# Quantised graph layer, two top-p attention steps, final normalisation

A Trainium2 kernel in raw Bass, and a series of changes to it. Each change is traced through the code, then its result is given.

Layer 0 quantises the input and weights, multiplies by the adjacency, normalises each of the 16 tiles, and splits the result into two float16 parts for accurate products. Two attention steps follow, ordered by `step_order`: PE forms logits in the `LB` banks, ACT copies and exponentiates them into `E`, and DVE finds a top-p threshold for four tiles at a time. The search brackets the threshold in rows of `g4` and falls back to a bisection in `general` when a row stays unresolved. `r_tiles` adds the adjacency term and `a_tiles` applies the thresholded attention. Five hand-written queues are ordered by counting semaphores, and `Chain` counts DVE instructions on `c_dve` so that dependent steps wait for earlier ones.

## The inputs

The reference program's inputs, by name, type and shape:

~~~text
x: float32 [2048, 512]
adj: float32 [2048, 2048]
L0_gnn_adj_scaling_factor: float32 []
L0_gnn_weight: float32 [512, 512]
L0_gnn_wgt_alpha: float32 []
L0_gnn_act_alpha: float32 []
L0_gnn_act_alpha2: float32 []
L1_gnn_W1: float32 [512, 64]
L1_gnn_W2: float32 [64, 64]
L1_gnn_W3: float32 [512, 64]
L1_gnn_U1_0: float32 [512, 512]
L1_gnn_U1_1: float32 [512, 512]
L1_gnn_U2_0: float32 [512, 512]
L1_gnn_U2_1: float32 [512, 512]
L1_gnn_gamma: float32 [512]
L1_gnn_beta: float32 [512]
~~~

## The kernel

This version passes the check below. Parts that the changes do not touch are left out, as marked.

~~~python
import numpy as np
import concourse.bass as bass
from concourse import mybir
from contextlib import ExitStack
F32, F16, I32 = mybir.dt.float32, mybir.dt.float16, mybir.dt.int32
ALU, ACT, AX = mybir.AluOpType, mybir.ActivationFunctionType, mybir.AxisListType
P = 128
N, D, DA = 2048, 512, 64
T = N // P
KC = D // P
G = 4
NG = T // G
CH = 512
NC = N // CH
ROUND = 12582912.0
EPS = 1e-5
SX, SW, SA, SV = 2.0 ** 10, 2.0 ** 8, 2.0 ** 10, 2.0 ** 8
LOG_SE = 13 * float(np.log(2.0))
E_TOP = 8200.0
TOP_P = 0.9
Z_P, PHI_P = 1.2816, 0.1755
SEARCH = (8, 8)
BISECT = 42
SLACK = 3.0
R_FIRST = 8
class Chain:
    def __init__(self, eng, sem, base=0):
        self.eng, self.sem, self.base, self.n = eng, sem, base, 0
    def __call__(self, ins, behind=0):
        self.n += 1
        ins.then_inc(self.sem, 1)
        self.eng.wait_ge(self.sem, self.base + self.n - behind)
def build(nc, x, adjT, scal, w, W1T, W2, W3, U10, U11, U20, U21, gamma, beta, out, FORCE=False):
    ctx = ExitStack()
    with ctx:
        def sb(name, shape, dt):
            return ctx.enter_context(nc.sbuf_tensor(name, shape, dt))
        def bank(name):
            return ctx.enter_context(nc.psum_tensor(name, [P, CH], F32))
        def sem(name):
            return ctx.enter_context(nc.semaphore(name))
        def dram(name, shape, dt):
            return nc.dram_tensor(name, shape, dt, kind="Internal").ap()
# ... lines 44 to 51 left out
        XR = sb("XR", [P, T, 2, D], F16)
        VR = sb("VR", [P, T, 2, D], F16)
        x_all = XR[:, :, :, :].rearrange("p t h d -> p t (h d)").bitcast(F32)
        E = sb("E", [P, 2 * G, N], F32)
# ... lines 56 to 58 left out
        EC = sb("EC", [P, 2, 2, CH], F16)
        ET = sb("ET", [P, 2, T, P], F16)
        AT = sb("AT", [P, 2, T, P], F16)
        WS = sb("WS", [P, N], F32)
        UW = sb("UW", [P, KC, 2, D], F16)
        WPK = sb("WPK", [P, KC, 2, 2, P], F16)
        gam = sb("gam", [P, D], F32)
        bet = sb("bet", [P, D], F32)
        XF = sb("XF", [P, D], F32)
        XHL = sb("XHL", [P, 2, D], F16)
        XT = sb("XT", [P, 2, KC, P], F16)
        PKf = sb("PKf", [P, 2 * P], F32)
        UO = sb("UO", [P, D], F32)
        RT = sb("RT", [P, D], F32)
        VHL = sb("VHL", [P, 2, D], F16)
        AD = sb("AD", [P, D], F32)
# ... lines 75 to 78 left out
        mean_w = sb("mean_w", [P, P], F32)
        sc = sb("sc", [P, 32], F32)
        mv = sb("mv", [P, T, 2], F32)
        st6 = sb("st6", [P, 4, 6], F32)
        rstd = sb("rstd", [P, T], F32)
        powc = sb("powc", [P, 2, T], F32)
        rinv = sb("rinv", [P, T], F32)
        rden = sb("rden", [P, 2 * G], F32)
        ls = sb("ls", [P, 2 * G, NC], F32)
        lq = sb("lq", [P, 2 * G, NC], F32)
        tot = sb("tot", [P, 2 * G], F32)
        nmx = sb("nmx", [P, 2 * G], F32)
        g4 = sb("g4", [P, 32, G], F32)
        gi2 = sb("gi2", [P, 4, G], I32)
        WSQ = sb("WSQ", [P, D], mybir.dt.bfloat16)
# ... lines 94 to 100 left out
        ZT = Khl[:, 0, 0:2 * D].bitcast(F32)
        XO = Khl[:, 0, 2 * D:4 * D].bitcast(F32)
# ... lines 103 to 115 left out
        LB = [bank("LB0"), bank("LB1")]
        TB = [bank("TB0"), bank("TB1")]
        AB, RB, XB, UB = bank("AB"), bank("RB"), bank("XB"), bank("UB")
# ... lines 119 to 127 left out
            s_pk, s_pkc, s_pklo = [sem(n) for n in (
                "s_xf", "s_xh", "s_xl", "s_xout", "s_xT", "s_xTc", "s_u", "s_ue", "s_uout",
                "s_v", "s_ve", "s_vh", "s_vl", "s_vout", "s_pk", "s_pkc", "s_pklo")]
        s_lf, s_lfree, s_lc, s_max, s_exp, s_gvar, s_gsig, s_lnu, s_u0, s_unres, s_any, s_kept = [
            sem(n) for n in ("s_lf", "s_lfree", "s_lc", "s_max", "s_exp", "s_gvar", "s_gsig", "s_lnu",
                             "s_u0", "s_unres", "s_any", "s_kept")]
        s_eh, s_el, s_ecfree, s_tf, s_tfree, s_et, s_a = [sem(n) for n in (
            "s_eh", "s_el", "s_ecfree", "s_tf", "s_tfree", "s_et", "s_a")]
        s_atin, s_adin, s_r, s_re, s_rsum, s_rout, s_xr, s_vr, s_u21in = [sem(n) for n in (
            "s_atin", "s_adin", "s_r", "s_re", "s_rsum", "s_rout", "s_xr", "s_vr", "s_u21in")]
        s_fin, s_y, s_fsum, s_fmean, s_fsq, s_frs, s_fn, s_res, s_out = [sem(n) for n in (
            "s_fin", "s_y", "s_fsum", "s_fmean", "s_fsq", "s_frs", "s_fn", "s_res", "s_out")]
        c_dve, c_act, c_pool = sem("c_dve"), sem("c_act"), sem("c_pool")
        block = ctx.enter_context(nc.Block())
        def weights_src(u):
            return u.rearrange("(k p) d -> p k d", p=P)
        def step_order(s, logits, r_tiles, a_tiles):
            logits(s, 0)
            r_tiles(s, 0, R_FIRST)
            for g in range(NG):
                if g + 1 < NG:
                    logits(s, g + 1)
                if g == NG - 1:
                    r_tiles(s, T - 2, 2)
                a_tiles(s, g)
                if g < NG - 1:
                    r_tiles(s, R_FIRST + 2 * g, 2)
        @block.sync
        def _(sp):
            sp.dma_start(w_raw, weights_src(w)).then_inc(s_win, 16)
            sp.dma_start(sc[:, 0:4], scal.partition_broadcast(P)).then_inc(s_scal, 16)
            sp.dma_start(x_all, x.rearrange("(t p) d -> p t d", p=P)).then_inc(s_xin, 16)
            sp.dma_start(w1t, W1T).then_inc(s_wsmall, 16)
# ... lines 161 to 173 left out
            def l0_stores(t):
                sp.wait_ge(s_x1, t + 1)
                sp.dma_start(x1_d[t], X1T).then_inc(s_x1out, 16)
            def x_store(n, t):
                sp.wait_ge(s_xl, n + 1)
                sp.wait_ge(s_xh, n + 1)
                sp.dma_start(x_parts[t], XHL[:, :, :]).then_inc(s_xout, 16)
            def post0_stores(t):
                x_store(t, t)
                sp.wait_ge(s_ue, t + 1)
                sp.dma_start(xu10_d[t], UO[:, :]).then_inc(s_uout, 16)
                sp.wait_ge(s_vl, t + 1)
                sp.dma_start(v_parts[t], VHL[:, :, :]).then_inc(s_vout, 16)
            def adj_in(t):
                sp.wait_ge(s_raw, 16 * t)
                sp.wait_ge(s_ah, t - 1)
                sp.wait_ge(s_al, t - 1)
                sp.dma_start(raw[:, t % 2, :], adjT[t]).then_inc(s_raw, 16)
            def at_out(t):
                sp.wait_ge(s_ah, t + 1)
                sp.wait_ge(s_al, t + 1)
                sp.dma_start(adj_parts[t], AT[:, :, :, :].rearrange("p h t c -> p h (t c)")).then_inc(s_atout, 16)
# ... lines 196 to 207 left out
            def logits(s, g):
                pass
            def r_tiles(s, t0, k):
                def at_in(t):
                    sp.wait_ge(s_r, t + s * T)
                    sp.dma_start(AT[:, :, :, :].rearrange("p h t c -> p h (t c)"), adj_parts[t]).then_inc(s_atin, 16)
                def ad_in(t):
                    sp.wait_ge(s_rsum, t + s * T)
                    sp.dma_start(AD[:, :], (z0_d if s else xu10_d)[t]).then_inc(s_adin, 16)
                def store(t):
                    if s == 0:
                        sp.wait_ge(s_vl, t + T + 1)
                        sp.dma_start(v_parts[t], VHL[:, :, :]).then_inc(s_vout, 16)
                    else:
                        sp.wait_ge(s_rsum, t + T + 1)
                        sp.dma_start(z1_d[t], RT[:, :]).then_inc(s_rout, 16)
# ... lines 224 to 264 left out
        def _(pool):
# ... lines 266 to 270 left out
            for m, v in ((ident, 1.0), (id_sa, SA), (id_sw, SW)):
                q.affine_select(out=m[:, :], in_=m[:, :], compare_op=ALU.not_equal, fill=v, base=0,
                                pattern=[[-1, P]], channel_multiplier=1).then_inc(s_ident, 1)
            q.memset(mean_w[:, :], 1.0 / P).then_inc(s_const, 1)
            q.memset(ones16[:, :], 1.0).then_inc(s_const, 1)
            q.memset(powc[:, 0, :], -0.5).then_inc(s_const, 1)
            q.memset(powc[:, 1, :], 0.5).then_inc(s_const, 1)
            q.memset(Plz[:, :], 0.0).then_inc(s_const, 1)
            pool.wait_ge(s_const, 4)
            pool.wait_ge(s_wvar, 1)
            q.tensor_tensor(sc[:, 11:12], sc[:, 10:11], powc[:, 0, 0:1], ALU.pow).then_inc(s_wscale, 1)
            pool.wait_ge(s_lnvar, 1)
            q.tensor_tensor(rstd[:, :], rstd[:, :], powc[:, 0, :], ALU.pow).then_inc(s_lnpow, 1)
            def x_lo(n):
                pool.wait_ge(s_xf, n + 1)
                pool.wait_ge(s_xh, n + 1)
                q.tensor_tensor(XHL[:, 1, :], XF[:, :], XHL[:, 0, :], ALU.subtract).then_inc(s_xl, 1)
            def pk_lo(n, s, t):
                i = bass.ts(t, P)
                pool.wait_ge(s_pkc, n + 1)
                pool.wait_ge(s_vl if s == 0 else s_xl, n + 1)
                q.tensor_tensor(Plz[0:DA, i], PKf[0:DA, 0:P], Phh[0:DA, i], ALU.subtract).then_inc(s_pklo, 1)
                pool.wait_ge(s_pklo, 2 * n + 1)
                q.tensor_tensor(Khl[DA:P, s, i], PKf[DA:P, P:2 * P], Khl[DA:P, s, i], ALU.subtract).then_inc(s_pklo, 1)
                pool.wait_ge(s_pklo, 2 * n + 2)
            def v_lo(m):
                pool.wait_ge(s_vh, m + 1)
                q.tensor_tensor(VHL[:, 1, :], RT[:, :], VHL[:, 0, :], ALU.subtract).then_inc(s_vl, 1)
            def l0(t):
                pool.wait_ge(s_var, t + 1)
                q.tensor_tensor(sc[:, 14:15], sc[:, 13:14], powc[:, 0, 0:1], ALU.pow).then_inc(s_pow, 1)
            l0(0)
            x_lo(0)
# ... lines 304 to 310 left out
            def any_row(gq):
                pool.wait_ge(s_unres, gq + 1)
                q.partition_all_reduce(flag[:, 1:2], flag[:, 0:1], P, bass.bass_isa.ReduceOp.max).then_inc(s_any, 1)
            def logits(s, g):
                if g:
                    any_row(s * NG + g - 1)
                pool.wait_ge(s_gvar, s * NG + g + 1)
                q.tensor_tensor(g4[:, 3, :], g4[:, 2, :], powc[:, 1, 0:G], ALU.pow).then_inc(s_gsig, 1)
            def r_tiles(s, t0, k):
                with pool.Fori(t0, t0 + k) as t:
                    r = t + s * T
                    pool.wait_ge(s_adin, 16 * r + 16)
                    pool.wait_ge(s_re, r + 1)
                    q.tensor_tensor(RT[:, :], RT[:, :], AD[:, :], ALU.add).then_inc(s_rsum, 1)
                    if s == 0:
                        v_lo(T + r)
            def a_tiles(s, g):
                with pool.Fori(g * G, g * G + G) as t:
                    qq = t + s * T
                    slot = t % (2 * G)
                    pool.wait_ge(s_kept, qq + 1)
                    for c in range(NC):
                        pool.wait_ge(s_eh, NC * qq + c + 1)
                        i = q.tensor_tensor(EC[:, c % 2, 1, :], E[:, slot, c * CH:(c + 1) * CH],
                                            EC[:, c % 2, 0, :], ALU.subtract)
# ... lines 336 to 370 left out
        def _(pe):
# ... lines 372 to 392 left out
            def adj_product(t):
                pe.wait_ge(s_ah, t + 1)
                pe.wait_ge(s_x1, t)
                for j in range(T):
                    mm(AB[:, :], AT[:, 0, j, :], sup[:, j, :], start=(j == 0), stop=False)
                    mm(LB[0][:, 0:1], AT[:, 0, j, :], ones16[:, :], start=(j == 0), stop=False)
                pe.wait_ge(s_al, t + 1)
                for j in range(T):
                    mm(AB[:, :], AT[:, 1, j, :], sup[:, j, :], start=False, stop=(j == T - 1))
                    i = mm(LB[0][:, 0:1], AT[:, 1, j, :], ones16[:, :], start=False, stop=(j == T - 1))
                i.then_inc(s_mm2, 1)
            def three(dst, hi, lo, whi, wlo, first=True, last=True):
                n = 0
                for a, b in ((hi, whi), (lo, whi), (hi, wlo)):
                    for k in range(KC):
                        i = mm(dst, a(k), b(k), start=(first and n == 0), stop=(last and n == 3 * KC - 1))
                        n += 1
                return i
            xh, xl = (lambda k: XT[:, 0, k, :]), (lambda k: XT[:, 1, k, :])
            def x_transposed(n):
                pe.wait_ge(s_xh, n + 1)
                pe.wait_ge(s_xl, n + 1)
                for h in range(2):
                    for k in range(KC):
                        i = tr(xb16[:, (h * KC + k) * P:(h * KC + k + 1) * P], XHL[:, h, k * P:(k + 1) * P], ident[:, :])
                i.then_inc(s_xT, 1)
                pe.wait_ge(s_xTc, n + 1)
            def pk_product(n):
                for w in range(2):
                    i = three(XB[:, w * P:(w + 1) * P], lambda k: WPK[:, k, w, 0, :], lambda k: WPK[:, k, w, 1, :], xh, xl)
                i.then_inc(s_pk, 1)
            def post0(n):
                pe.wait_ge(s_pkc, n)
                x_transposed(n)
                pe.wait_ge(s_ue, n)
                three(UB[:, :], xh, xl, lambda k: U10p[:, k, 0, :], lambda k: U10p[:, k, 1, :]).then_inc(s_u, 1)
                pe.wait_ge(s_ve, n)
                three(RB[:, :], xh, xl, lambda k: U11p[:, k, 0, :], lambda k: U11p[:, k, 1, :]).then_inc(s_v, 1)
                pk_product(n)
# ... lines 432 to 440 left out
            def logits(s, g):
                pe.wait_ge(s_pklo, 2 * T * (s + 1))
                with pe.Fori(g * G, g * G + G) as t:
                    for c in range(NC):
# ... lines 445 to 451 left out
                        else:
                            pe.wait_ge(s_lc, NC * t)
                        keys = Khl[:, s, c * CH:(c + 1) * CH]
                        mm(LB[c % 2][:, :], Phh[:, bass.ts(t, P)], keys, start=True, stop=False)
                        mm(LB[c % 2][:, :], Plz[:, bass.ts(t, P)], keys, start=False, stop=True).then_inc(s_lf, 1)
            def r_tiles(s, t0, k):
                pe.wait_ge(s_vr, 16 * (s + 1))
                with pe.Fori(t0, t0 + k) as t:
                    r = t + s * T
                    pe.wait_ge(s_atin, 16 * r + 16)
                    pe.wait_ge(s_re, r)
                    mm(RB[:, :], id_sa[:, :], VR[:, t, 0, :], start=True, stop=False)
                    mm(RB[:, :], id_sa[:, :], VR[:, t, 1, :], start=False, stop=False)
                    for j in range(T):
                        for a, b in ((0, 0), (0, 1), (1, 0)):
                            i = mm(RB[:, :], AT[:, a, j, :], VR[:, j, b, :], start=False, stop=(j == T - 1 and a == 1))
                    i.then_inc(s_r, 1)
            def a_tiles(s, g):
# ... lines 470 to 472 left out
                with pe.Fori(g * G, g * G + G) as t:
                    qq = t + s * T
                    n = qq + T
                    for c in range(NC):
                        m = NC * qq + c
                        pe.wait_ge(s_eh, m + 1)
                        if s or g or c >= 2:
                            pe.wait_ge(s_et, m - 1)
                        else:
                            pe.wait_ge(s_et, NC * qq)
                        pe.wait_ge(s_el, m + 1)
                        for h in range(2):
                            for b in range(CH // P):
                                i = tr(TB[c % 2][:, :].bitcast(F16)[:, (h * NC + b) * P:(h * NC + b + 1) * P],
                                       EC[:, c % 2, h, b * P:(b + 1) * P], ident[:, :])
                        i.then_inc(s_tf, 1)
                    pe.wait_ge(s_xf, n)
                    for c in range(NC):
                        pe.wait_ge(s_et, NC * qq + c + 1)
                        for b in range(CH // P):
                            j = c * (CH // P) + b
                            for x_, y_ in ((0, 0), (0, 1), (1, 0)):
                                i = mm(AB[:, :], ET[:, x_, j, :], XR[:, j, y_, :], start=(j == 0 and x_ == y_ == 0),
                                       stop=(j == T - 1 and x_ == 1))
                    i.then_inc(s_a, 1)
                    if s == 0:
                        pe.wait_ge(s_pkc, n)
# ... lines 500 to 511 left out
        def _(act):
            a = nc.scalar.activation
            for n in range(4):
                act.wait_ge(s_uin, 16 * (n + 1))
                dst = (U10p, U11p, UW, AT[:, :, :, :].rearrange("p h t c -> p (h t c)")
                       .rearrange("p (k h d) -> p k h d", k=KC, h=2))[n]
                a(dst[:, :, 0, :], u_raw, ACT.Copy, scale=SW).then_inc(s_upart_h, 1)
            with act.Fori(0, T) as t:
                act.wait_ge(s_xqT, t + 1)
                act.wait_ge(s_mm1, t)
                a(XT[:, 0, :, :].rearrange("p k c -> p (k c)"), xb16[:, 0:D], ACT.Copy).then_inc(s_xqTc, 1)
            def adj_hi(t):
                act.wait_ge(s_raw, 16 * t + 16)
                act.wait_ge(s_mm2, t)
                act.wait_ge(s_atout, 16 * t)
                a(AT[:, 0, :, :].rearrange("p t c -> p (t c)"), raw[:, t % 2, :], ACT.Copy, scale=SA).then_inc(s_ah, 1)
            def x_hi(n, stored):
                act.wait_ge(s_xf, n + 1)
                act.wait_ge(s_xT, n)
                act.wait_ge(s_xout, 16 * stored)
                a(XHL[:, 0, :], XF[:, :], ACT.Copy).then_inc(s_xh, 1)
            def x_transposed(n):
                act.wait_ge(s_xT, n + 1)
                a(XT[:, :, :, :].rearrange("p h k c -> p (h k c)"), xb16, ACT.Copy).then_inc(s_xTc, 1)
            def pk(n, s, t):
                act.wait_ge(s_pk, n + 1)
                act.wait_ge(s_pklo, 2 * n)
                a(PKf[:, :], XB[:, 0:2 * P], ACT.Copy, scale=SV / (SX * SW)).then_inc(c_act, 1)
                a(Phh[:, bass.ts(t, P)], XB[:, 0:P], ACT.Copy, scale=SV / (SX * SW)).then_inc(c_act, 1)
                a(Khl[:, s, bass.ts(t, P)], XB[:, P:2 * P], ACT.Copy, scale=SV / (SX * SW)).then_inc(s_pkc, 1)
            def v_hi(m, stored):
                act.wait_ge(s_vout, 16 * stored)
                a(VHL[:, 0, :], RT[:, :], ACT.Copy).then_inc(s_vh, 1)
            def post0(t):
                x_transposed(t)
                act.wait_ge(s_u, t + 1)
                act.wait_ge(s_uout, 16 * t)
                a(UO[:, :], UB[:, :], ACT.Copy, scale=SV / (SX * SW)).then_inc(s_ue, 1)
                act.wait_ge(s_v, t + 1)
                act.wait_ge(s_vl, t)
                a(RT[:, :], RB[:, :], ACT.Copy, scale=SV / (SX * SW)).then_inc(s_ve, 1)
                act.wait_ge(s_ve, t + 1)
                v_hi(t, t)
                pk(t, 0, t)
# ... lines 556 to 567 left out
            def logits(s, g):
# ... lines 569 to 571 left out
                for t in range(G):
                    qq, slot = gq * G + t, (gq % 2) * G + t
                    if gq >= 2:
                        act.wait_ge(s_el, NC * (qq - 2 * G + 1))
                    for c in range(NC):
                        act.wait_ge(s_lf, NC * qq + c + 1)
                        a(E[:, slot, c * CH:(c + 1) * CH], LB[c % 2][:, :], ACT.Copy, scale=1.0 / (SV * SV),
                          accum_out=ls[:, slot, c:c + 1]).then_inc(c_act, 1)
                        act.wait_ge(s_lc, NC * qq + c)
                        a(WSQ[:, :], LB[c % 2][:, :], ACT.Square, scale=1.0 / (SV * SV),
                          accum_out=lq[:, slot, c:c + 1]).then_inc(s_lc, 1)
                for t in range(G):
                    qq, slot = gq * G + t, (gq % 2) * G + t
                    act.wait_ge(s_max, qq + 1)
                    a(E[:, slot, :], E[:, slot, :], ACT.Exp, bias=nmx[:, slot:slot + 1],
                      accum_out=tot[:, slot:slot + 1]).then_inc(s_exp, 1)
                    if t == 1:
                        act.wait_ge(s_lnu, gq + 1)
                        a(u0[:, :], g4[:, 10, :], ACT.Exp).then_inc(s_u0, 1)
            def r_tiles(s, t0, k):
                with act.Fori(t0, t0 + k) as t:
                    r = t + s * T
                    act.wait_ge(s_r, r + 1)
                    if s == 0:
                        act.wait_ge(s_vl, r + T)
                    else:
                        act.wait_ge(s_vl, 2 * T)
                        act.wait_ge(s_rout, 16 * t)
                    a(RT[:, :], RB[:, :], ACT.Copy, scale=rinv[:, bass.ds(t, 1)]).then_inc(s_re, 1)
                    if s == 0:
                        act.wait_ge(s_rsum, r + 1)
                        v_hi(r + T, r + T)
            def a_tiles(s, g):
                with act.Fori(g * G, g * G + G) as t:
                    qq = t + s * T
                    n = qq + T
                    slot = t % (2 * G)
                    act.wait_ge(s_kept, qq + 1)
                    def split(c):
                        m = NC * qq + c
                        if s or g or c >= 2:
                            act.wait_ge(s_tf, m - 1)
                        else:
                            act.wait_ge(s_tf, NC * qq)
                        a(EC[:, c % 2, 0, :], E[:, slot, c * CH:(c + 1) * CH], ACT.Copy).then_inc(s_eh, 1)
                    def collect(c):
                        m = NC * qq + c
                        act.wait_ge(s_tf, m + 1)
                        act.wait_ge(s_a, qq)
                        b = CH // P
                        a(ET[:, :, c * b:(c + 1) * b, :],
                          TB[c % 2][:, :].bitcast(F16).rearrange("p (h b c) -> p h b c", h=2, b=b),
                          ACT.Copy).then_inc(s_et, 1)
                    split(0)
                    split(1)
                    for c in range(NC):
                        collect(c)
                        if c + 2 < NC:
                            split(c + 2)
                    act.wait_ge(s_a, qq + 1)
                    act.wait_ge(s_xl, n)
                    act.wait_ge(s_kept, qq + 1)
                    a(XF[:, :], AB[:, :], ACT.Copy, scale=rden[:, bass.ds(slot, 1)]).then_inc(s_xf, 1)
                    act.wait_ge(s_xf, n + 1)
                    act.wait_ge(s_xT, n)
                    act.wait_ge(s_xout, 16 * (n if s == 0 else 2 * T))
                    a(XHL[:, 0, :], XF[:, :], ACT.Copy).then_inc(s_xh, 1)
                    x_transposed(n)
                    act.wait_ge(s_u, n + 1)
                    if s == 0:
                        act.wait_ge(s_uout, 16 * n)
                        a(UO[:, :], UB[:, :], ACT.Copy, scale=SV / (SX * SW)).then_inc(s_ue, 1)
                        pk(n, 1, t)
                    else:
                        act.wait_ge(s_out, 16 * t)
                        a(UO[:, :], UB[:, :], ACT.Copy, scale=SV / (SX * SW)).then_inc(s_ue, 1)
                        act.wait_ge(s_y, t + 1)
                        a(WSQ[:, :], UO[:, :], ACT.Copy, accum_out=fst[:, 0:1]).then_inc(s_fsum, 1)
                        act.wait_ge(s_fmean, t + 1)
                        a(WSQ[:, :], UO[:, :], ACT.Square, bias=fst[:, 1:2], accum_out=fst[:, 2:3]).then_inc(s_fsq, 1)
                        act.wait_ge(s_frs, t + 1)
                        a(UO[:, :], UO[:, :], ACT.Identity, scale=fst[:, 4:5], bias=fst[:, 5:6]).then_inc(s_fn, 1)
            step_order(0, logits, r_tiles, a_tiles)
            step_order(1, logits, r_tiles, a_tiles)
        @block.vector
        def _(dve):
# ... lines 658 to 666 left out
            dve.wait_ge(s_scal, 16)
            v.tensor_copy(sc[:, 5:6], sc[:, 16:17]).then_inc(s_vmean, 1)
            dve.wait_ge(s_wstat, 1)
            NW = D * D
# ... lines 671 to 693 left out
            for wi in range(2):
                src = AD[:, wi * KC * DA:(wi + 1) * KC * DA].rearrange("p (k c) -> p k c", k=KC)
                for half in range(2):
                    c = slice(half * DA, (half + 1) * DA)
                    v.tensor_copy(WPK[:, :, wi, 0, c], src).then_inc(s_wpk, 1)
                    dve.wait_ge(s_wpk, 4 * wi + 2 * half + 1)
                    v.tensor_tensor(WPK[:, :, wi, 1, c], src, WPK[:, :, wi, 0, c], ALU.subtract).then_inc(s_wpk, 1)
            for n in range(4):
                dst = (U10p, U11p, UW, AT[:, :, :, :].rearrange("p h t c -> p (h t c)")
                       .rearrange("p (k h d) -> p k h d", k=KC, h=2))[n]
                dve.wait_ge(s_upart_h, n + 1)
                v.scalar_tensor_tensor(dst[:, :, 1, :], u_raw, SW, dst[:, :, 0, :], ALU.mult,
                                       ALU.subtract).then_inc(s_upart_l, 1)
            dve.wait_ge(s_lnpow, 1)
            base, per = ch.n, 6
            with dve.Fori(0, T) as t:
# ... lines 710 to 713 left out
                dve.wait_ge(s_xqT, t)
                v.tensor_scalar(xq, tmp, ROUND, ROUND, ALU.add, ALU.subtract).then_inc(s_xq, 1)
                dve.wait_ge(s_mm1, t + 1)
                ct(v.tensor_scalar(X1T, AB[:, :], sc[:, 22:23], sc[:, 23:24], ALU.mult, ALU.mult))
                ct(v.tensor_scalar(X1T, X1T, 0.0, sc[:, 21:22], ALU.max, ALU.mult))
                ct(v.tensor_scalar(X1T, X1T, 1.0, 15.0, ALU.min, ALU.mult))
                v.tensor_scalar(sup[:, t, :], X1T, ROUND, ROUND, ALU.add, ALU.subtract).then_inc(s_sup, 1)
                assert ct.n == per
            base += per * T
            def adj_lo(t):
                dve.wait_ge(s_ah, t + 1)
                v.scalar_tensor_tensor(AT[:, 1, :, :].rearrange("p t c -> p (t c)"), raw[:, t % 2, :], SA,
                                       AT[:, 0, :, :].rearrange("p t c -> p (t c)"), ALU.mult,
                                       ALU.subtract).then_inc(s_al, 1)
            per0 = 7
            def layer0(t):
                ct = Chain(dve, c_dve, t * per0 + base)
                adj_lo(t)
                dve.wait_ge(s_mm2, t + 1)
                dve.wait_ge(s_x1out, 16 * t)
                ct(v.tensor_scalar(sc[:, 25:26], LB[0][:, 0:1], 1.0 / SA, 1.0, ALU.mult, ALU.add))
                ct(v.tensor_scalar(sc[:, 25:26], sc[:, 25:26], 1e-12, SA, ALU.max, ALU.mult))
                ct(v.reciprocal(rinv[:, bass.ds(t, 1)], sc[:, 25:26]))
                v.scalar_tensor_tensor(X1T, AB[:, :], sc[:, 24:25], x_all[:, t, :], ALU.mult, ALU.add).then_inc(s_x1, 1)
                dve.wait_ge(s_x1, t + 1)
                ct(v.bn_stats(st6[:, 0, :], X1T))
                ct(v.bn_aggr(mv[:, 0, :], st6[:, 0, :]))
                v.tensor_scalar(sc[:, 13:14], mv[:, 0, 1:2], EPS, None, ALU.add).then_inc(s_var, 1)
                dve.wait_ge(s_pow, t + 1)
                dve.wait_ge(s_xl, t)
                ct(v.tensor_scalar(tmp, X1T, mv[:, 0, 0:1], sc[:, 14:15], ALU.subtract, ALU.mult))
                v.tensor_scalar(XF[:, :], tmp, 0.0, SX, ALU.max, ALU.mult).then_inc(s_xf, 1)
                assert ct.n == per0 - 1
            with dve.Fori(0, T) as t:
                layer0(t)
                v.tensor_copy(sc[:, 26:27], sc[:, 25:26]).then_inc(c_dve, 1)
            base += per0 * T
            MEAN, MSQ, VAR, SIG, LO, FLO, HI, FHI, U, F_, LNU, TGT, A1, A2, A3, A4, THR, NXT, BAD, DEN, C0 = range(21)
            def row(k):
                return g4[:, k, :]
            def pair(k):
                return g4[:, k:k + 2, :]
            junk = [WS[:, :].bitcast(mybir.dt.bfloat16)[:, h * N:(h + 1) * N] for h in range(2)]
            def s_of(e, t, k, op):
                return v.scalar_tensor_tensor(junk[t % 2], e, g4[:, k, t:t + 1], e, op, ALU.mult,
                                              accum_out=g4[:, F_, t:t + 1])
            def both(k):
                return g4[:, k:k + 1, :].broadcast_to([P, 2, G])
            def general(par):
                dr = lambda i: v.drain()
                v.memset(row(LO), 0.25)
                v.memset(row(HI), E_TOP)
                dr(0)
                with dve.Fori(0, BISECT):
                    v.tensor_tensor(row(U), row(LO), row(HI), ALU.add); dr(0)
                    v.tensor_scalar(row(U), row(U), 0.5, None, ALU.mult); dr(0)
                    for t in range(G):
                        s_of(E[:, par * G + t, :], t, U, ALU.is_ge); dr(0)
                    v.tensor_tensor(row(A1), row(F_), row(TGT), ALU.is_ge); dr(0)
                    v.tensor_tensor(row(A2), row(A1), row(U), ALU.mult); dr(0)
                    v.tensor_tensor(row(LO), row(LO), row(A2), ALU.max); dr(0)
                    v.scalar_tensor_tensor(row(A3), row(A1), 2 * E_TOP, row(U), ALU.mult, ALU.add); dr(0)
                    v.tensor_tensor(row(HI), row(HI), row(A3), ALU.min); dr(0)
                v.tensor_copy(row(THR), row(LO)); dr(0)
                for t in range(G):
                    s_of(E[:, par * G + t, :], t, THR, ALU.is_gt); dr(0)
                v.tensor_tensor(row(A1), row(TGT), row(F_), ALU.subtract); dr(0)
                v.reciprocal(row(A2), row(THR)); dr(0)
                v.tensor_tensor(row(A1), row(A1), row(A2), ALU.mult); dr(0)
                v.tensor_scalar(row(A1), row(A1), 1.0, None, ALU.add); dr(0)
                c16 = WS[:, :].bitcast(F16)
                cnt = [c16[:, 0:N], c16[:, N:2 * N]]
# ... lines 786 to 795 left out
                    v.scalar_tensor_tensor(cnt[k], e, thr, cnt[k], ALU.is_equal, ALU.mult); dr(0)
                    v.scalar_tensor_tensor(e, cnt[k], 1.0, e, ALU.is_lt, ALU.mult); dr(0)
            def group(gq, par, ct):
                tiles = [(par * G + t, t) for t in range(G)]
                sl = slice(par * G, par * G + G)
                dve.wait_ge(s_lc, NC * G * gq + NC * G)
                v.tensor_reduce(row(MEAN), ls[:, sl, :], AX.X, ALU.add).then_inc(c_dve, 1)
                ct.n += 1
                ct(v.tensor_reduce(row(MSQ), lq[:, sl, :], AX.X, ALU.add))
                ct(v.tensor_scalar(pair(MEAN), pair(MEAN), 1.0 / N, None, ALU.mult))
                ct(v.tensor_tensor(row(A1), row(MEAN), row(MEAN), ALU.mult))
                ct(v.tensor_tensor(row(VAR), row(MSQ), row(A1), ALU.subtract))
                ct(v.tensor_scalar(row(VAR), row(VAR), 1e-12, None, ALU.max))
                v.tensor_copy(row(C0), row(VAR)).then_inc(s_gvar, 1)
# ... lines 810 to 815 left out
                ct(v.tensor_tensor(row(A1), row(MEAN), row(VAR), ALU.add))
                ct(v.scalar_tensor_tensor(row(A1), row(SIG), -Z_P, row(A1), ALU.mult, ALU.add))
                ct(v.tensor_tensor(row(A1), row(A1), nmx[:, sl], ALU.add))
                v.tensor_scalar(row(LNU), row(A1), LOG_SE - 0.05, None, ALU.min).then_inc(s_lnu, 1)
                v.memset(row(LO), 0.0)
                v.memset(row(HI), E_TOP)
                v.memset(row(FHI), 0.0).then_inc(c_dve, 1)
                ct.n += 1
                dve.wait_ge(s_u0, gq + 1)
                ct(v.tensor_copy(row(U), u0[:, :]))
                for it in range(SEARCH_N):
                    for slot, t in tiles:
                        if it == 0:
                            dve.wait_ge(s_exp, G * gq + t + 1)
                        ct(s_of(E[:, slot, :], t, U, ALU.is_gt), behind=(1 if t < G - 1 else 0))
                    if it == 0:
                        ct(v.tensor_scalar(row(TGT), tot[:, sl], TOP_P, None, ALU.mult))
                        ct(v.tensor_copy(row(FLO), tot[:, sl]))
                    ct(v.tensor_tensor(gi2[:, 0:2, :], both(F_), both(TGT), ALU.is_lt))
                    ct(v.tensor_tensor(gi2[:, 2:4, :], both(F_), both(TGT), ALU.is_ge))
                    ct(v.copy_predicated(pair(HI), gi2[:, 0:2, :], pair(U)))
                    ct(v.copy_predicated(pair(LO), gi2[:, 2:4, :], pair(U)))
                    if it == 0:
                        ct(v.reciprocal(row(A1), tot[:, sl]))
                        ct(v.tensor_tensor(row(A1), row(A1), row(F_), ALU.mult))
                        ct(v.tensor_scalar(row(A1), row(A1), TOP_P, 1.0 / PHI_P, ALU.subtract, ALU.mult))
                        ct(v.tensor_tensor(row(A1), row(A1), row(SIG), ALU.mult))
                        ct(v.tensor_tensor(row(A2), row(F_), row(TGT), ALU.is_ge))
                        ct(v.tensor_scalar(row(A2), row(A2), 0.6, -0.3, ALU.mult, ALU.add))
                        ct(v.tensor_tensor(row(A1), row(A1), row(A2), ALU.add))
                        ct(v.tensor_scalar(row(A1), row(A1), -0.7, 2.0, ALU.max, ALU.min))
                        ct(v.scalar_tensor_tensor(row(U), row(A1), 1.0, row(U), ALU.add, ALU.mult))
                        ct(v.tensor_scalar(row(A2), row(HI), 0.5, 0.5 * E_TOP, ALU.mult, ALU.add))
                        ct(v.tensor_tensor(row(U), row(U), row(A2), ALU.min))
                    elif it < SEARCH_N - 1:
                        if it >= SEARCH_N - 3:
                            ct(v.scalar_tensor_tensor(row(A1), row(U), -SLACK, row(TGT), ALU.mult, ALU.add))
                            ct(v.tensor_tensor(row(A1), row(FLO), row(A1), ALU.subtract))
                        else:
                            ct(v.tensor_tensor(row(A1), row(FLO), row(TGT), ALU.subtract))
                        ct(v.tensor_tensor(row(A2), row(FLO), row(FHI), ALU.subtract))
                        ct(v.reciprocal(row(A2), row(A2)))
                        ct(v.tensor_tensor(row(A1), row(A1), row(A2), ALU.mult))
                        ct(v.tensor_scalar(row(A1), row(A1), 0.02, 0.98, ALU.max, ALU.min))
                        ct(v.tensor_tensor(row(A2), row(HI), row(LO), ALU.subtract))
                        ct(v.tensor_tensor(row(A1), row(A1), row(A2), ALU.mult))
                        ct(v.tensor_tensor(row(U), row(LO), row(A1), ALU.add))
                for slot, t in tiles:
                    ct(v.scalar_tensor_tensor(WS[:, :], E[:, slot, :], g4[:, HI, t:t + 1], E[:, slot, :],
                                              ALU.is_le, ALU.mult))
                    ct(v.max(w8[:, t, :], WS[:, :]))
                ct(v.tensor_copy(pre[:, :, 0], row(FHI)))
                for k in range(8):
                    ct(v.tensor_tensor(pre[:, :, k + 1], pre[:, :, k], w8[:, :, k], ALU.add))
                ct(v.tensor_tensor(ge[:, :, :], pre[:, :, :], g4[:, TGT, :].unsqueeze(2).broadcast_to([P, G, 9]), ALU.is_ge))
                ct(v.scalar_tensor_tensor(h8[:, :, :], ge[:, :, 0:8], 2 * E_TOP, w8[:, :, :], ALU.mult, ALU.add))
                ct(v.tensor_reduce(row(THR), h8[:, :, :], AX.X, ALU.min))
                ct(v.tensor_tensor(h8[:, :, :], ge[:, :, 0:8], w8[:, :, :], ALU.mult))
                ct(v.tensor_reduce(row(NXT), h8[:, :, :], AX.X, ALU.max))
                ct(v.tensor_tensor(row(BAD), row(NXT), row(THR), ALU.is_ge))
                ct(v.tensor_tensor(row(BAD), row(BAD), ge[:, :, 7], ALU.subtract))
                ct(v.tensor_scalar(row(BAD), row(BAD), 1.0, None, ALU.add))
                v.tensor_reduce(flag[:, 0:1], row(BAD), AX.X, ALU.max).then_inc(s_unres, 1)
                dve.wait_ge(s_any, gq + 1)
                any_row = dve.value_load(flag[0:1, 1:2].bitcast(I32))
                with dve.If(any_row != (1 if FORCE else 0)):
                    general(par)
                for slot, t in tiles:
                    i = v.scalar_tensor_tensor(E[:, slot, :], E[:, slot, :], g4[:, THR, t:t + 1], E[:, slot, :],
                                               ALU.is_ge, ALU.mult, accum_out=g4[:, DEN, t:t + 1])
                    ct(i)
                    v.reciprocal(rden[:, slot:slot + 1], g4[:, DEN, t:t + 1]).then_inc(s_kept, 1)
            start = base
            for s in range(2):
                SEARCH_N = SEARCH[s]
                PER = 2 * (43 + 16 * SEARCH_N)
                with dve.Fori(0, NG // 2) as pr:
                    ct = Chain(dve, c_dve, pr * PER + start)
                    for par in range(2):
                        group(2 * pr + par + s * NG, par, ct)
                    assert ct.n == PER, (ct.n, PER)
                start += PER * (NG // 2)
_INS = ["x", "adjT", "scal", "w", "W1T", "W2", "W3", "U10", "U11", "U20", "U21", "gamma", "beta"]
def kernel(x, adj, L0_gnn_adj_scaling_factor, L0_gnn_weight, L0_gnn_wgt_alpha, L0_gnn_act_alpha, L0_gnn_act_alpha2,
# ... lines 900 to 913 left out
    args = [nc.dram_tensor(k, arrays[k].shape, _mybir.dt.float32, kind="ExternalInput").ap() for k in _INS]
    out = nc.dram_tensor("out", (T, P, D), _mybir.dt.float32, kind="ExternalOutput").ap()
# ... lines 916 to 919 left out
~~~

## The check

Each version is built for the chip and then run in the instruction-level simulator with its race detector on. The run must end, and the outputs must be finite and agree with the reference within bounds. A version can fail by a data race (a PSUM bank conflict among them), a semaphore race, a deadlock, NaN or inf, wrong values, a read of memory that it has not written, or a refusal by the build. The simulator fills memory that was never written with NaN and refuses most reads of bytes that still belong to an earlier tile.

## Change 1, to the kernel above

~~~diff
--- before.py
+++ after.py
@@ -26,10 +26,10 @@
 class Chain:
     def __init__(self, eng, sem, base=0):
         self.eng, self.sem, self.base, self.n = eng, sem, base, 0
-    def __call__(self, ins, behind=0):
+    def __call__(self, ins):
         self.n += 1
         ins.then_inc(self.sem, 1)
-        self.eng.wait_ge(self.sem, self.base + self.n - behind)
+        self.eng.wait_ge(self.sem, self.base + self.n)
 def build(nc, x, adjT, scal, w, W1T, W2, W3, U10, U11, U20, U21, gamma, beta, out, FORCE=False):
     ctx = ExitStack()
     with ctx:
@@ -131,8 +131,8 @@
         s_lf, s_lfree, s_lc, s_max, s_exp, s_gvar, s_gsig, s_lnu, s_u0, s_unres, s_any, s_kept = [
             sem(n) for n in ("s_lf", "s_lfree", "s_lc", "s_max", "s_exp", "s_gvar", "s_gsig", "s_lnu",
                              "s_u0", "s_unres", "s_any", "s_kept")]
-        s_eh, s_el, s_ecfree, s_tf, s_tfree, s_et, s_a = [sem(n) for n in (
-            "s_eh", "s_el", "s_ecfree", "s_tf", "s_tfree", "s_et", "s_a")]
+        s_eh, s_el, s_ecfree, s_tf, s_tfree, s_et, s_a, s_ae = [sem(n) for n in (
+            "s_eh", "s_el", "s_ecfree", "s_tf", "s_tfree", "s_et", "s_a", "s_ae")]
         s_atin, s_adin, s_r, s_re, s_rsum, s_rout, s_xr, s_vr, s_u21in = [sem(n) for n in (
             "s_atin", "s_adin", "s_r", "s_re", "s_rsum", "s_rout", "s_xr", "s_vr", "s_u21in")]
         s_fin, s_y, s_fsum, s_fmean, s_fsq, s_frs, s_fn, s_res, s_out = [sem(n) for n in (
@@ -288,11 +288,8 @@
             def pk_lo(n, s, t):
                 i = bass.ts(t, P)
                 pool.wait_ge(s_pkc, n + 1)
-                pool.wait_ge(s_vl if s == 0 else s_xl, n + 1)
                 q.tensor_tensor(Plz[0:DA, i], PKf[0:DA, 0:P], Phh[0:DA, i], ALU.subtract).then_inc(s_pklo, 1)
-                pool.wait_ge(s_pklo, 2 * n + 1)
                 q.tensor_tensor(Khl[DA:P, s, i], PKf[DA:P, P:2 * P], Khl[DA:P, s, i], ALU.subtract).then_inc(s_pklo, 1)
-                pool.wait_ge(s_pklo, 2 * n + 2)
             def v_lo(m):
                 pool.wait_ge(s_vh, m + 1)
                 q.tensor_tensor(VHL[:, 1, :], RT[:, :], VHL[:, 0, :], ALU.subtract).then_inc(s_vl, 1)
@@ -486,7 +483,7 @@
                                 i = tr(TB[c % 2][:, :].bitcast(F16)[:, (h * NC + b) * P:(h * NC + b + 1) * P],
                                        EC[:, c % 2, h, b * P:(b + 1) * P], ident[:, :])
                         i.then_inc(s_tf, 1)
-                    pe.wait_ge(s_xf, n)
+                    pe.wait_ge(s_ae, qq)
                     for c in range(NC):
                         pe.wait_ge(s_et, NC * qq + c + 1)
                         for b in range(CH // P):
@@ -576,8 +573,7 @@
                     for c in range(NC):
                         act.wait_ge(s_lf, NC * qq + c + 1)
                         a(E[:, slot, c * CH:(c + 1) * CH], LB[c % 2][:, :], ACT.Copy, scale=1.0 / (SV * SV),
-                          accum_out=ls[:, slot, c:c + 1]).then_inc(c_act, 1)
-                        act.wait_ge(s_lc, NC * qq + c)
+                          accum_out=ls[:, slot, c:c + 1])
                         a(WSQ[:, :], LB[c % 2][:, :], ACT.Square, scale=1.0 / (SV * SV),
                           accum_out=lq[:, slot, c:c + 1]).then_inc(s_lc, 1)
                 for t in range(G):
@@ -631,8 +627,8 @@
                     act.wait_ge(s_a, qq + 1)
                     act.wait_ge(s_xl, n)
                     act.wait_ge(s_kept, qq + 1)
-                    a(XF[:, :], AB[:, :], ACT.Copy, scale=rden[:, bass.ds(slot, 1)]).then_inc(s_xf, 1)
-                    act.wait_ge(s_xf, n + 1)
+                    a(XF[:, :], AB[:, :], ACT.Copy, scale=rden[:, bass.ds(slot, 1)]).then_inc(s_ae, 1)
+                    act.wait_ge(s_ae, qq + 1)
                     act.wait_ge(s_xT, n)
                     act.wait_ge(s_xout, 16 * (n if s == 0 else 2 * T))
                     a(XHL[:, 0, :], XF[:, :], ACT.Copy).then_inc(s_xh, 1)
@@ -753,9 +749,8 @@
                 return g4[:, k, :]
             def pair(k):
                 return g4[:, k:k + 2, :]
-            junk = [WS[:, :].bitcast(mybir.dt.bfloat16)[:, h * N:(h + 1) * N] for h in range(2)]
             def s_of(e, t, k, op):
-                return v.scalar_tensor_tensor(junk[t % 2], e, g4[:, k, t:t + 1], e, op, ALU.mult,
+                return v.scalar_tensor_tensor(WS[:, :], e, g4[:, k, t:t + 1], e, op, ALU.mult,
                                               accum_out=g4[:, F_, t:t + 1])
             def both(k):
                 return g4[:, k:k + 1, :].broadcast_to([P, 2, G])
@@ -768,7 +763,8 @@
                     v.tensor_tensor(row(U), row(LO), row(HI), ALU.add); dr(0)
                     v.tensor_scalar(row(U), row(U), 0.5, None, ALU.mult); dr(0)
                     for t in range(G):
-                        s_of(E[:, par * G + t, :], t, U, ALU.is_ge); dr(0)
+                        s_of(E[:, par * G + t, :], t, U, ALU.is_ge)
+                    dr(0)
                     v.tensor_tensor(row(A1), row(F_), row(TGT), ALU.is_ge); dr(0)
                     v.tensor_tensor(row(A2), row(A1), row(U), ALU.mult); dr(0)
                     v.tensor_tensor(row(LO), row(LO), row(A2), ALU.max); dr(0)
@@ -776,7 +772,8 @@
                     v.tensor_tensor(row(HI), row(HI), row(A3), ALU.min); dr(0)
                 v.tensor_copy(row(THR), row(LO)); dr(0)
                 for t in range(G):
-                    s_of(E[:, par * G + t, :], t, THR, ALU.is_gt); dr(0)
+                    s_of(E[:, par * G + t, :], t, THR, ALU.is_gt)
+                dr(0)
                 v.tensor_tensor(row(A1), row(TGT), row(F_), ALU.subtract); dr(0)
                 v.reciprocal(row(A2), row(THR)); dr(0)
                 v.tensor_tensor(row(A1), row(A1), row(A2), ALU.mult); dr(0)
@@ -827,7 +824,8 @@
                     for slot, t in tiles:
                         if it == 0:
                             dve.wait_ge(s_exp, G * gq + t + 1)
-                        ct(s_of(E[:, slot, :], t, U, ALU.is_gt), behind=(1 if t < G - 1 else 0))
+                        i = s_of(E[:, slot, :], t, U, ALU.is_gt)
+                    ct(i)
                     if it == 0:
                         ct(v.tensor_scalar(row(TGT), tot[:, sl], TOP_P, None, ALU.mult))
                         ct(v.tensor_copy(row(FLO), tot[:, sl]))
@@ -888,7 +886,7 @@
             start = base
             for s in range(2):
                 SEARCH_N = SEARCH[s]
-                PER = 2 * (43 + 16 * SEARCH_N)
+                PER = 2 * (43 + 13 * SEARCH_N)
                 with dve.Fori(0, NG // 2) as pr:
                     ct = Chain(dve, c_dve, pr * PER + start)
                     for par in range(2):
~~~

The change gives the scaled `XF` copies their own semaphore `s_ae`, drops several same-engine waits on Pool and ACT, and lets the `s_of` calls share `WS` with one wait or drain per batch. Two things are to be checked: whether every remaining wait on `s_xf` is still reached without the `a_tiles` increments, and whether successive `s_of` writes to `WS` are ordered with one closing wait.

`layer0` raises `s_xf` 16 times. In `a_tiles`, `n = qq + T` starts at 16: `x_lo(16)` needs `s_xf` at 17, PE's `x_transposed(16)` needs `s_xl` at 17, and ACT's needs `s_xT` at 17, so the three would park. The four `s_of` calls of a search step write all of `WS` and only the fourth is counted, so those writes are unordered too. Both faults lie behind `pe.wait_ge(s_pklo, 2 * T * (s + 1))`, which needs `pk_lo` of all 16 tiles.

`pk_lo` itself lost the `n + 1` wait on `s_vl`, which `v_lo(n)` met from earlier on Pool. `v_lo(n)` spans 128 partitions, and core 4 reads rows 64 to 79. The `Khl[DA:P, s, i]` subtraction starts at partition 64, and the simulator counts cores from an instruction's first partition, so core 0 takes its rows 64 to 79.

The Trainium skill's GPSIMD page lets a core start the next instruction once its own share is done. `s_pkc` follows `s_vh`, not `s_vl` at `n + 1`. At tile 0 two cores read one partition group unordered: a race.

Verdict: it fails with a data race.

Result: the version failed with a data race.

~~~text
RaceCondition: Serialization hazard (Pool instruction with Q7 core 4 reading SBUF partitions 64-79 then Pool instruction with Q7 core 0 reading SBUF partitions 64-79): the earlier instruction is Pool instruction #22 and engine Pool is only synchronized with Pool instructions through #20 when the current instruction issues; two Q7 cores both reading, or both writing, the same 16 SBUF partitions at the same time can corrupt data and hang the Pool engine (seen on trn2 hardware). Make the Pool engine wait for the earlier instruction's completion before it issues the current one.
Earlier instruction:
[cut]
~~~

## Change 2, to the kernel above

~~~diff
--- before.py
+++ after.py
@@ -30,6 +30,9 @@
         self.n += 1
         ins.then_inc(self.sem, 1)
         self.eng.wait_ge(self.sem, self.base + self.n - behind)
+    def free(self, ins):
+        self.n += 1
+        ins.then_inc(self.sem, 1)
 def build(nc, x, adjT, scal, w, W1T, W2, W3, U10, U11, U20, U21, gamma, beta, out, FORCE=False):
     ctx = ExitStack()
     with ctx:
@@ -82,6 +85,7 @@
         st6 = sb("st6", [P, 4, 6], F32)
         rstd = sb("rstd", [P, T], F32)
         powc = sb("powc", [P, 2, T], F32)
+        cst = sb("cst", [P, 3], F32)
         rinv = sb("rinv", [P, T], F32)
         rden = sb("rden", [P, 2 * G], F32)
         ls = sb("ls", [P, 2 * G, NC], F32)
@@ -733,10 +737,10 @@
                 dve.wait_ge(s_x1out, 16 * t)
                 ct(v.tensor_scalar(sc[:, 25:26], LB[0][:, 0:1], 1.0 / SA, 1.0, ALU.mult, ALU.add))
                 ct(v.tensor_scalar(sc[:, 25:26], sc[:, 25:26], 1e-12, SA, ALU.max, ALU.mult))
-                ct(v.reciprocal(rinv[:, bass.ds(t, 1)], sc[:, 25:26]))
                 v.scalar_tensor_tensor(X1T, AB[:, :], sc[:, 24:25], x_all[:, t, :], ALU.mult, ALU.add).then_inc(s_x1, 1)
                 dve.wait_ge(s_x1, t + 1)
                 ct(v.bn_stats(st6[:, 0, :], X1T))
+                ct.free(v.reciprocal(rinv[:, bass.ds(t, 1)], sc[:, 25:26]))
                 ct(v.bn_aggr(mv[:, 0, :], st6[:, 0, :]))
                 v.tensor_scalar(sc[:, 13:14], mv[:, 0, 1:2], EPS, None, ALU.add).then_inc(s_var, 1)
                 dve.wait_ge(s_pow, t + 1)
@@ -799,8 +803,7 @@
                 tiles = [(par * G + t, t) for t in range(G)]
                 sl = slice(par * G, par * G + G)
                 dve.wait_ge(s_lc, NC * G * gq + NC * G)
-                v.tensor_reduce(row(MEAN), ls[:, sl, :], AX.X, ALU.add).then_inc(c_dve, 1)
-                ct.n += 1
+                ct.free(v.tensor_reduce(row(MEAN), ls[:, sl, :], AX.X, ALU.add))
                 ct(v.tensor_reduce(row(MSQ), lq[:, sl, :], AX.X, ALU.add))
                 ct(v.tensor_scalar(pair(MEAN), pair(MEAN), 1.0 / N, None, ALU.mult))
                 ct(v.tensor_tensor(row(A1), row(MEAN), row(MEAN), ALU.mult))
@@ -819,8 +822,7 @@
                 v.tensor_scalar(row(LNU), row(A1), LOG_SE - 0.05, None, ALU.min).then_inc(s_lnu, 1)
                 v.memset(row(LO), 0.0)
                 v.memset(row(HI), E_TOP)
-                v.memset(row(FHI), 0.0).then_inc(c_dve, 1)
-                ct.n += 1
+                ct.free(v.memset(row(FHI), 0.0))
                 dve.wait_ge(s_u0, gq + 1)
                 ct(v.tensor_copy(row(U), u0[:, :]))
                 for it in range(SEARCH_N):
@@ -831,9 +833,11 @@
                     if it == 0:
                         ct(v.tensor_scalar(row(TGT), tot[:, sl], TOP_P, None, ALU.mult))
                         ct(v.tensor_copy(row(FLO), tot[:, sl]))
-                    ct(v.tensor_tensor(gi2[:, 0:2, :], both(F_), both(TGT), ALU.is_lt))
+                    ct(v.tensor_tensor(gi2[:, 0:2, :], both(F_), both(TGT), ALU.is_lt), behind=1)
                     ct(v.tensor_tensor(gi2[:, 2:4, :], both(F_), both(TGT), ALU.is_ge))
-                    ct(v.copy_predicated(pair(HI), gi2[:, 0:2, :], pair(U)))
+                    ct.free(v.scalar_tensor_tensor(row(A3), row(U), -SLACK if it >= SEARCH_N - 3 else 0.0,
+                                                   row(TGT), ALU.mult, ALU.add))
+                    ct.free(v.copy_predicated(pair(HI), gi2[:, 0:2, :], pair(U)))
                     ct(v.copy_predicated(pair(LO), gi2[:, 2:4, :], pair(U)))
                     if it == 0:
                         ct(v.reciprocal(row(A1), tot[:, sl]))
@@ -848,11 +852,7 @@
                         ct(v.tensor_scalar(row(A2), row(HI), 0.5, 0.5 * E_TOP, ALU.mult, ALU.add))
                         ct(v.tensor_tensor(row(U), row(U), row(A2), ALU.min))
                     elif it < SEARCH_N - 1:
-                        if it >= SEARCH_N - 3:
-                            ct(v.scalar_tensor_tensor(row(A1), row(U), -SLACK, row(TGT), ALU.mult, ALU.add))
-                            ct(v.tensor_tensor(row(A1), row(FLO), row(A1), ALU.subtract))
-                        else:
-                            ct(v.tensor_tensor(row(A1), row(FLO), row(TGT), ALU.subtract))
+                        ct.free(v.tensor_tensor(row(A1), row(FLO), row(A3), ALU.subtract))
                         ct(v.tensor_tensor(row(A2), row(FLO), row(FHI), ALU.subtract))
                         ct(v.reciprocal(row(A2), row(A2)))
                         ct(v.tensor_tensor(row(A1), row(A1), row(A2), ALU.mult))
@@ -863,8 +863,8 @@
                 for slot, t in tiles:
                     ct(v.scalar_tensor_tensor(WS[:, :], E[:, slot, :], g4[:, HI, t:t + 1], E[:, slot, :],
                                               ALU.is_le, ALU.mult))
+                    ct.free(v.tensor_copy(pre[:, t, 0:1], g4[:, FHI, t:t + 1]))
                     ct(v.max(w8[:, t, :], WS[:, :]))
-                ct(v.tensor_copy(pre[:, :, 0], row(FHI)))
                 for k in range(8):
                     ct(v.tensor_tensor(pre[:, :, k + 1], pre[:, :, k], w8[:, :, k], ALU.add))
                 ct(v.tensor_tensor(ge[:, :, :], pre[:, :, :], g4[:, TGT, :].unsqueeze(2).broadcast_to([P, G, 9]), ALU.is_ge))
@@ -876,6 +876,7 @@
                 ct(v.tensor_tensor(row(BAD), row(BAD), ge[:, :, 7], ALU.subtract))
                 ct(v.tensor_scalar(row(BAD), row(BAD), 1.0, None, ALU.add))
                 v.tensor_reduce(flag[:, 0:1], row(BAD), AX.X, ALU.max).then_inc(s_unres, 1)
+                dve.wait_ge(s_const, 1)
                 dve.wait_ge(s_any, gq + 1)
                 any_row = dve.value_load(flag[0:1, 1:2].bitcast(I32))
                 with dve.If(any_row != (1 if FORCE else 0)):
@@ -888,7 +889,7 @@
             start = base
             for s in range(2):
                 SEARCH_N = SEARCH[s]
-                PER = 2 * (43 + 16 * SEARCH_N)
+                PER = 2 * (44 + 17 * SEARCH_N)
                 with dve.Fori(0, NG // 2) as pr:
                     ct = Chain(dve, c_dve, pr * PER + start)
                     for par in range(2):
~~~

The change adds `Chain.free`, which counts an instruction without waiting, applies it to several DVE steps, precomputes the search target in `row(A3)`, and splits the `pre` copy per tile. Two things are to be checked: whether each `ct.free` result, `A3`, `A1`, `pre` and `rinv` included, is waited for before its next use, and whether `PER` and `per0` equal the increments issued.

In `layer0` the counted order is now two `tensor_scalar`, `bn_stats`, the reciprocal, `bn_aggr` and the `tmp` step. The wait on `bn_aggr` needs five increments, and the reciprocal's is the fourth, so `rinv` lands before `s_var` and `s_xf` are raised. In `group`, the second `gi2` comparison waits in full for both halves. `A3` and the copy into `pair(HI)` then run beside the copy into `pair(LO)`: they write different rows, only read `U`, `F_`, `TGT` and `gi2`, and that last copy waits for all three. `A1` is closed by the wait on `A2`, before their product. Each `pre[:, t, 0:1]` is closed by the wait on `v.max`, before the `k` loop.

`layer0` still issues six chained increments plus one copy, which is `per0 = 7`. Per group, `A3` adds 8 over 8 steps, steps 5 and 6 lose one each, and the `pre` copy grows from 1 to 4. The total goes from 171 to 180, equal to `44 + 17 * 8`, so the bases of later trips agree. The added `s_const` wait needs one of five memset increments.

Verdict: it passes the check.

Result: the version passed the check.

## Change 3, to the kernel above

~~~diff
--- before.py
+++ after.py
@@ -827,7 +827,8 @@
                     for slot, t in tiles:
                         if it == 0:
                             dve.wait_ge(s_exp, G * gq + t + 1)
-                        ct(s_of(E[:, slot, :], t, U, ALU.is_gt), behind=(1 if t < G - 1 else 0))
+                        i = s_of(E[:, slot, :], t, U, ALU.is_gt)
+                    ct(i)
                     if it == 0:
                         ct(v.tensor_scalar(row(TGT), tot[:, sl], TOP_P, None, ALU.mult))
                         ct(v.tensor_copy(row(FLO), tot[:, sl]))
@@ -888,7 +889,7 @@
             start = base
             for s in range(2):
                 SEARCH_N = SEARCH[s]
-                PER = 2 * (43 + 16 * SEARCH_N)
+                PER = 2 * (43 + 13 * SEARCH_N)
                 with dve.Fori(0, NG // 2) as pr:
                     ct = Chain(dve, c_dve, pr * PER + start)
                     for par in range(2):
~~~

The change issues the `G` `s_of` calls of each search step in `group` with a single increment and wait on the last, and lowers `PER` accordingly. Two things are to be checked: whether the `s_of` calls that share a `junk` half are ordered with no wait between them, and whether the wait on the last call covers all four `F_` columns before `gi2` is computed.

`s_of` writes `junk[t % 2]`, a half of `WS` holding 2048 bfloat16 elements, so calls 0 and 2 share one half and calls 1 and 3 the other. In the version it starts from, the wait after call 1 with `behind=1` covered call 0 before call 2 was issued. Now calls 0 to 2 carry no increment. At `it == 0` the waits between them are on `s_exp`, which ACT raises, and these say nothing about call 0's write. Call 2 therefore writes half 0 with nothing showing that call 0 has finished. The Trainium skill's VectorE page says the flush between operations is not a data-visibility fence, so this is a write-write race on `WS` in the first search step.

`ct(i)` counts one increment, that of call 3, and stands after all four are issued. It precedes the `gi2` read, but it cannot order call 2 behind call 0. `PER` is consistent: three fewer increments per step turn 16 into 13. A chip's `F_` sums are in separate columns and the product in `junk` is a by-product, so the overlapped writes break only the detector's rule.

Verdict: it fails with a data race.

Result: the version failed with a data race.

~~~text
RaceCondition: Single-core race (core 0)
WRITE(WS) without proper synchronization with prior op WRITE(WS) which is DVE instruction #397, but this WRITE is only synchronized with DVE instructions through #396.
Prior Instruction I-6465 : DVE TensorScalarPtr wait:S[s_exp]>=R[DVE_tmp_6462] out=[dt.bfloat16@WS_set:[[4096, 128], [1, 2048]], dt.float32@g4_set+36:[[128, 128], [1, 1]]] in=[dt.float32@E_set:[[16384, 128], [1, 2048]], dt.float32@g4_set+32:[[128, 128], [1, 1]], dt.float32@E_set:[[16384, 128], [1, 2048]]] op0=AluOpType.is_gt reverse0=False op1=AluOpType.mult reverse1=False apply_transpose=False is_tensor_scalar_addr=False is_scalar_tensor_tensor=True is_tensor_tensor_scan=False negate_second_output=False 
[cut]
~~~

## Change 4, to the kernel above

~~~diff
--- before.py
+++ after.py
@@ -26,10 +26,10 @@
 class Chain:
     def __init__(self, eng, sem, base=0):
         self.eng, self.sem, self.base, self.n = eng, sem, base, 0
-    def __call__(self, ins, behind=0):
+    def __call__(self, ins):
         self.n += 1
         ins.then_inc(self.sem, 1)
-        self.eng.wait_ge(self.sem, self.base + self.n - behind)
+        self.eng.wait_ge(self.sem, self.base + self.n)
 def build(nc, x, adjT, scal, w, W1T, W2, W3, U10, U11, U20, U21, gamma, beta, out, FORCE=False):
     ctx = ExitStack()
     with ctx:
@@ -131,8 +131,8 @@
         s_lf, s_lfree, s_lc, s_max, s_exp, s_gvar, s_gsig, s_lnu, s_u0, s_unres, s_any, s_kept = [
             sem(n) for n in ("s_lf", "s_lfree", "s_lc", "s_max", "s_exp", "s_gvar", "s_gsig", "s_lnu",
                              "s_u0", "s_unres", "s_any", "s_kept")]
-        s_eh, s_el, s_ecfree, s_tf, s_tfree, s_et, s_a = [sem(n) for n in (
-            "s_eh", "s_el", "s_ecfree", "s_tf", "s_tfree", "s_et", "s_a")]
+        s_eh, s_el, s_ecfree, s_tf, s_tfree, s_et, s_a, s_ae = [sem(n) for n in (
+            "s_eh", "s_el", "s_ecfree", "s_tf", "s_tfree", "s_et", "s_a", "s_ae")]
         s_atin, s_adin, s_r, s_re, s_rsum, s_rout, s_xr, s_vr, s_u21in = [sem(n) for n in (
             "s_atin", "s_adin", "s_r", "s_re", "s_rsum", "s_rout", "s_xr", "s_vr", "s_u21in")]
         s_fin, s_y, s_fsum, s_fmean, s_fsq, s_frs, s_fn, s_res, s_out = [sem(n) for n in (
@@ -486,7 +486,7 @@
                                 i = tr(TB[c % 2][:, :].bitcast(F16)[:, (h * NC + b) * P:(h * NC + b + 1) * P],
                                        EC[:, c % 2, h, b * P:(b + 1) * P], ident[:, :])
                         i.then_inc(s_tf, 1)
-                    pe.wait_ge(s_xf, n)
+                    pe.wait_ge(s_ae, qq)
                     for c in range(NC):
                         pe.wait_ge(s_et, NC * qq + c + 1)
                         for b in range(CH // P):
@@ -576,8 +576,7 @@
                     for c in range(NC):
                         act.wait_ge(s_lf, NC * qq + c + 1)
                         a(E[:, slot, c * CH:(c + 1) * CH], LB[c % 2][:, :], ACT.Copy, scale=1.0 / (SV * SV),
-                          accum_out=ls[:, slot, c:c + 1]).then_inc(c_act, 1)
-                        act.wait_ge(s_lc, NC * qq + c)
+                          accum_out=ls[:, slot, c:c + 1])
                         a(WSQ[:, :], LB[c % 2][:, :], ACT.Square, scale=1.0 / (SV * SV),
                           accum_out=lq[:, slot, c:c + 1]).then_inc(s_lc, 1)
                 for t in range(G):
@@ -631,8 +630,8 @@
                     act.wait_ge(s_a, qq + 1)
                     act.wait_ge(s_xl, n)
                     act.wait_ge(s_kept, qq + 1)
-                    a(XF[:, :], AB[:, :], ACT.Copy, scale=rden[:, bass.ds(slot, 1)]).then_inc(s_xf, 1)
-                    act.wait_ge(s_xf, n + 1)
+                    a(XF[:, :], AB[:, :], ACT.Copy, scale=rden[:, bass.ds(slot, 1)]).then_inc(s_ae, 1)
+                    act.wait_ge(s_ae, qq + 1)
                     act.wait_ge(s_xT, n)
                     act.wait_ge(s_xout, 16 * (n if s == 0 else 2 * T))
                     a(XHL[:, 0, :], XF[:, :], ACT.Copy).then_inc(s_xh, 1)
@@ -753,9 +752,8 @@
                 return g4[:, k, :]
             def pair(k):
                 return g4[:, k:k + 2, :]
-            junk = [WS[:, :].bitcast(mybir.dt.bfloat16)[:, h * N:(h + 1) * N] for h in range(2)]
             def s_of(e, t, k, op):
-                return v.scalar_tensor_tensor(junk[t % 2], e, g4[:, k, t:t + 1], e, op, ALU.mult,
+                return v.scalar_tensor_tensor(WS[:, :], e, g4[:, k, t:t + 1], e, op, ALU.mult,
                                               accum_out=g4[:, F_, t:t + 1])
             def both(k):
                 return g4[:, k:k + 1, :].broadcast_to([P, 2, G])
@@ -768,7 +766,8 @@
                     v.tensor_tensor(row(U), row(LO), row(HI), ALU.add); dr(0)
                     v.tensor_scalar(row(U), row(U), 0.5, None, ALU.mult); dr(0)
                     for t in range(G):
-                        s_of(E[:, par * G + t, :], t, U, ALU.is_ge); dr(0)
+                        s_of(E[:, par * G + t, :], t, U, ALU.is_ge)
+                    dr(0)
                     v.tensor_tensor(row(A1), row(F_), row(TGT), ALU.is_ge); dr(0)
                     v.tensor_tensor(row(A2), row(A1), row(U), ALU.mult); dr(0)
                     v.tensor_tensor(row(LO), row(LO), row(A2), ALU.max); dr(0)
@@ -776,7 +775,8 @@
                     v.tensor_tensor(row(HI), row(HI), row(A3), ALU.min); dr(0)
                 v.tensor_copy(row(THR), row(LO)); dr(0)
                 for t in range(G):
-                    s_of(E[:, par * G + t, :], t, THR, ALU.is_gt); dr(0)
+                    s_of(E[:, par * G + t, :], t, THR, ALU.is_gt)
+                dr(0)
                 v.tensor_tensor(row(A1), row(TGT), row(F_), ALU.subtract); dr(0)
                 v.reciprocal(row(A2), row(THR)); dr(0)
                 v.tensor_tensor(row(A1), row(A1), row(A2), ALU.mult); dr(0)
@@ -827,7 +827,8 @@
                     for slot, t in tiles:
                         if it == 0:
                             dve.wait_ge(s_exp, G * gq + t + 1)
-                        ct(s_of(E[:, slot, :], t, U, ALU.is_gt), behind=(1 if t < G - 1 else 0))
+                        i = s_of(E[:, slot, :], t, U, ALU.is_gt)
+                    ct(i)
                     if it == 0:
                         ct(v.tensor_scalar(row(TGT), tot[:, sl], TOP_P, None, ALU.mult))
                         ct(v.tensor_copy(row(FLO), tot[:, sl]))
@@ -888,7 +889,7 @@
             start = base
             for s in range(2):
                 SEARCH_N = SEARCH[s]
-                PER = 2 * (43 + 16 * SEARCH_N)
+                PER = 2 * (43 + 13 * SEARCH_N)
                 with dve.Fori(0, NG // 2) as pr:
                     ct = Chain(dve, c_dve, pr * PER + start)
                     for par in range(2):
~~~

The change signals the scaled `XF` copy on a new semaphore `s_ae`, drops the ACT waits between logits passes, and has all `s_of` calls write full `WS` with one wait or drain per batch. Two things are to be checked: whether every remaining wait on `s_xf` can be met by the increments left, and whether back-to-back `s_of` writes to `WS` are ordered.

`layer0` raises `s_xf` 16 times, and the `a_tiles` copy no longer adds to it. At `n = 16`, `x_lo(n)` waits for 17, PE's `x_transposed(n)` waits for `s_xl` at 17 and ACT's for `s_xT` at 17, so the queues would park there. In `group`, four `s_of` calls write all of `WS` with only the fourth counted, which leaves them unordered. Both faults come late: `group` first waits on `s_lc` for `NC * G`, or 16, Square passes, and `a_tiles` waits on `s_kept` from `group`.

Those Square passes run in ACT's `logits`. At the first tile `c = 0` writes all 512 columns of `WSQ`. For `c = 1` the one wait before its two activations is `s_lf` at 2, which PE raises for `LB[1]`, another bank. The deleted `act.wait_ge(s_lc, NC * qq + c)` had required the first Square.

With no wait or drain in its place, the second Square writes `WSQ` unordered with the first: a race. The sums go to separate `lq` columns, so only the detector's rule is broken here.

Verdict: it fails with a data race.

Result: the version failed with a data race.

~~~text
RaceCondition: Single-core race (core 0)
WRITE(WSQ) without proper synchronization with prior op WRITE(WSQ) which is Activation instruction #166, but this WRITE is only synchronized with Activation instructions through #164.
Prior Instruction I-4459 : ACT Activation out=[dt.bfloat16@WSQ_set:[[512, 128], [1, 512]], dt.float32@lq_set:[[32, 128], [1, 1]]] in=[dt.float32@LB0_set:[[512, 128], [1, 512]], 0, 0.0000152587890625, 0] func=ActivationFunctionType.Square  update:S[s_lc]++1
Current Instruction I-4462 : ACT Activation out=[dt.bfloat16@WSQ_set:[[512, 128], [1, 512]], dt.float32@lq_set+1:[[32, 128], [1, 1]]] in=[dt.float32@LB1_set:[[512, 128], [1, 512]], 0, 0.0000152587890625, 0] func=ActivationFunctionType.Square  update:S[s_lc]++1
~~~
